# A change to a kernel

A Trainium2 kernel in Tile for eight cores. Each change is traced through the code before it is run; then its result is given, and at the end why.

## The inputs

From the reference program:

~~~python
kernel_name = 'mk_seq_postln_d1_jaxref_r8_f10af3'
~~~

The reference program's inputs, by name, type and shape, before any split over the cores:

~~~text
L0_attn_x: bfloat16 [4, 512, 128]
L0_attn_W_qkv: bfloat16 [384, 128]
L0_attn_W_out: bfloat16 [128, 128]
L0_ffn_gate_w: bfloat16 [64, 128]
L0_ffn_gate_bias: bfloat16 [64]
L0_ffn_Wg: bfloat16 [64, 88, 128]
L0_ffn_Wu: bfloat16 [64, 88, 128]
L0_ffn_Wd: bfloat16 [64, 128, 88]
L0_ffn_Sg: bfloat16 [176, 128]
L0_ffn_Su: bfloat16 [176, 128]
L0_ffn_Sd: bfloat16 [128, 176]
~~~

## The kernel

This version passes the check below.

~~~python
import numpy as np
import ml_dtypes
import concourse.bass as bass
from concourse import mybir
F32 = mybir.dt.float32
BF = mybir.dt.bfloat16
F16 = mybir.dt.float16
ACT = mybir.ActivationFunctionType
ALU = mybir.AluOpType
CORES = ("core_a", "core_b", "hbm")
SC = 0.0625
DEN_MIN = 1e-6 * (8.0 ** 0.5) * SC
def input_shard_spec():
    return {
        "L0_attn_x": (("core_a", "core_b"), None, None),
        "L0_ffn_Wg": (CORES, None, None),
        "L0_ffn_Wu": (CORES, None, None),
        "L0_ffn_Wd": (CORES, None, None),
        "L0_ffn_Sg": (CORES, None),
        "L0_ffn_Su": (CORES, None),
        "L0_ffn_Sd": (None, CORES),
    }
def _tables():
    p = np.arange(128)
    causal = (p[:, None] <= p[None, :]) * SC
    head = (p[:, None] // 8 == np.arange(16)[None, :]) * SC
    blk = np.repeat(head[:, :, None], 9, axis=2).reshape(128, 144)
    jm = (p[:, None] // 8 % 4 == np.arange(4)[None, :]).astype(np.float32)
    fl = np.tile(np.array([[0.0, 1.0]], np.float32), (128, 1))
    c32 = np.concatenate([jm, fl], axis=1).astype(np.float32)
    tab = np.concatenate([causal.astype(np.float16), blk.astype(np.float16),
                          np.ascontiguousarray(c32).view(np.float16)], axis=1)
    e2 = np.zeros((65, 8, 128))
    for c in range(8):
        for r in range(120):
            e2[8 * c + r % 8, c, r] = 1.0
        e2[64, c, 120:] = 1.0
    return np.ascontiguousarray(tab), e2.reshape(65, 1024).astype(ml_dtypes.bfloat16)
def kernel(tc, ins, outs):
    nc = tc.nc
    PE, DVE, ACTE, POOL, SP = nc.tensor, nc.vector, nc.scalar, nc.gpsimd, nc.sync
    ins = {k: v[tuple(slice(None) for _ in v.shape)] for k, v in ins.items()}
    out = outs[0][:, :, :]
    tab_np, e2_np = _tables()
    tab_d = nc.inline_tensor(tab_np, "ctab")
    e2_d = nc.inline_tensor(e2_np, "e2tab")
    x_d = ins["L0_attn_x"]
    from contextlib import ExitStack
    with ExitStack() as es:
        cst = es.enter_context(tc.sbuf_pool(name="cst", bufs=1))
        wk = es.enter_context(tc.sbuf_pool(name="wk", bufs=1))
        rot = es.enter_context(tc.sbuf_pool(name="rot", bufs=6))
        ps = es.enter_context(tc.psum_pool(name="ps", bufs=7))
        pacc = es.enter_context(tc.psum_pool(name="pacc", bufs=1))
        def bank(dt=F32):
            return ps.tile([128, 512 if dt == F32 else 1024], dt, name="bank", tag="bank")
        wA = wk.tile([128, 8, 1152], BF, name="wA")
        wB = wk.tile([128, 8, 1152], BF, name="wB")
        every = wk.tile([128, 8, 256], BF, name="every")
        cc = es.enter_context(tc.collective(replica_groups=[list(range(8))],
                                            shared_outs=[wA[:], wB[:], every[:]], sems=3))
        es.enter_context(tc.manual_schedule())
        def send(k, dst, src):
            n = cc.remote_dma_broadcast_einops(dst[:], src, remote_sem=cc.sems[k], repeat="R p f -> S p R f")
            cc.wait_inc(cc.sems[k], n, acquire=[dst[:]])
        xs = wk.tile([128, 4, 128], BF, name="xs")
        wq = wk.tile([128, 3, 128], BF, name="wq")
        natG = wk.tile([128, 768], BF, name="natG")
        natU = wk.tile([128, 768], BF, name="natU")
        natD = wk.tile([128, 768], BF, name="natD")
        tab = cst.tile([128, 284], F16, name="tab")
        wo = wk.tile([128, 128], BF, name="wo")
        gw = wk.tile([64, 128], BF, name="gw")
        gbias = cst.tile([128, 64], BF, name="gbias")
        e2 = cst.tile([65, 8, 128], BF, name="e2")
        SP.dma_start(out=xs[:], in_=x_d[0].rearrange("(c p) e -> p c e", p=128))
        ACTE.dma_start(out=wq[:], in_=ins["L0_attn_W_qkv"].rearrange("(s o) e -> o s e", o=128))
        DVE.memset(natG[96:128, :], 0.0)
        DVE.memset(natU[96:128, :], 0.0)
        DVE.memset(natD[:], 0.0)
        gu = []
        for nat, w, s in ((natG, "L0_ffn_Wg", "L0_ffn_Sg"), (natU, "L0_ffn_Wu", "L0_ffn_Su")):
            W = ins[w].rearrange("e i h -> e (i h)")
            S = ins[s].rearrange("i h -> (i h)")
            gu.append([(nat[0:112, :], W[:, 0:14 * 768].rearrange("e (i f) -> i e f", i=14)),
                       (nat[112:120, 0:512], W[:, 14 * 768:88 * 128]),
                       (nat[120:123, :], S[0:3 * 768].rearrange("(r f) -> r f", r=3)),
                       (nat[123:124, 0:512], S[3 * 768:22 * 128].rearrange("(r f) -> r f", r=1))])
        for k in range(4):
            SP.dma_start(out=gu[0][k][0], in_=gu[0][k][1])
            ACTE.dma_start(out=gu[1][k][0], in_=gu[1][k][1])
            if k == 0:
                SP.dma_start(out=tab[:], in_=tab_d[:, :])
        SP.dma_start(out=wo[:], in_=ins["L0_attn_W_out"])
        SP.dma_start(out=gw[:], in_=ins["L0_ffn_gate_w"])
        SP.dma_start(out=gbias[:], in_=ins["L0_ffn_gate_bias"].partition_broadcast(128))
        SP.dma_start(out=e2[:], in_=e2_d[:, :].rearrange("k (c r) -> k c r", c=8))
        ACTE.preload_act_table(ACT.Exp)
        idb = cst.tile([128, 128], BF, name="idb")
        idh = cst.tile([128, 128], F16, name="idh")
        idf = cst.tile([128, 128], F32, name="idf")
        neg = cst.tile([128, 128], BF, name="neg")
        def ident(t):
            POOL.memset(t[:], 0.0)
            POOL.affine_select(out=t[:], in_=t[:], compare_op=ALU.not_equal, fill=1.0,
                               base=0, pattern=[[-1, 128]], channel_multiplier=1)
        ident(idb)
        nD = natD[:].rearrange("h (e i) -> h e i", e=8)
        POOL.dma_start(out=nD[:, :, 0:88], in_=ins["L0_ffn_Wd"].rearrange("e h i -> h e i"))
        POOL.dma_start(out=nD[:, 0:3, 90:96], in_=ins["L0_ffn_Sd"][:, 0:18].rearrange("h (r t) -> h r t", t=6))
        POOL.dma_start(out=nD[:, 3, 90:94], in_=ins["L0_ffn_Sd"][:, 18:22])
        POOL.memset(neg[:], 0.0)
        POOL.affine_select(out=neg[:], in_=neg[:], compare_op=ALU.is_ge, fill=-1.0e30,
                           base=0, pattern=[[1, 128]], channel_multiplier=-1)
        POOL.tensor_copy(idh[:], idb[:])
        ident(idf)
        ones = cst.tile([1, 128], BF, name="ones")
        mone = cst.tile([128, 1], F32, name="mone")
        V = wk.tile([128, 4, 16, 9], F16, name="V")
        DVE.memset(ones[:], 1.0)
        DVE.memset(mone[:], -1.0)
        DVE.memset(V[:, :, :, 8:9], 1.0)
        one512 = ones[:].unsqueeze(1).to_broadcast([1, 4, 128])
        one256 = ones[:].unsqueeze(1).to_broadcast([1, 2, 128])
        half_pe = PE.partition_id() % 2
        half_dv = DVE.partition_id() % 2
        xT = wk.tile([128, 512], BF, name="xT")
        wqT = wk.tile([128, 384], BF, name="wqT")
        pb = bank(BF)
        for c in range(4):
            PE.transpose(pb[:, c * 128:(c + 1) * 128], xs[:, c, :], idb[:])
        DVE.tensor_copy(xT[:], pb[:, 0:512])
        pb = bank(BF)
        for c in range(3):
            PE.transpose(pb[:, c * 128:(c + 1) * 128], wq[:, c, :], idb[:])
        ACTE.copy(wqT[:], pb[:, 0:384])
        own = xT[:, bass.ds(half_pe * 256, 256)]
        pqk = bank()
        PE.matmul(pqk[:].rearrange("p (a b) -> p a b", b=128), lhsT=ones[:], rhs=one512, start=True, stop=False,
                  skip_group_check=True)
        PE.matmul(pqk[:, 0:256], lhsT=wqT[:, 0:128], rhs=own, start=False, stop=False, skip_group_check=True)
        PE.matmul(pqk[:, 256:512], lhsT=wqT[:, 128:256], rhs=own, start=False, stop=True, skip_group_check=True)
        qkT = wk.tile([128, 512], F16, name="qkT")
        eqk = wk.tile([128, 512], F32, name="eqk")
        ACTE.activation(eqk[:], pqk[:], ACT.Exp, bias=mone[:])
        DVE.scalar_tensor_tensor(qkT[:], eqk[:], 1.0, pqk[:], op0=ALU.min, op1=ALU.max)
        jm = tab[:, 272:280].bitcast(F32)
        fl = tab[:, 280:284].bitcast(F32)
        qx = wk.tile([128, 4, 256], F16, name="qx")
        for j in range(4):
            eng = DVE if j < 2 else POOL
            eng.tensor_scalar(qx[:, j, :], qkT[:, 0:256], jm[:, j:j + 1], None, op0=ALU.mult)
        K = wk.tile([128, 4, 128], F16, name="K")
        for g in (1, 0):
            pkv = bank()
            for c in range(2):
                if g == 0:
                    lt = xT[:, c * 128:(c + 1) * 128]
                else:
                    lt = xT[:, bass.ds(half_pe * 256 + c * 128, 128)]
                PE.matmul(pkv[:, c * 256:(c + 1) * 256], lhsT=lt, rhs=wqT[:, 128:384], start=(c == 0), stop=False,
                          skip_group_check=True)
                PE.matmul(pkv[:, c * 256:c * 256 + 128], lhsT=ones[:], rhs=ones[:],
                          start=False, stop=(c == 1), skip_group_check=True)
            pv = pkv[:].rearrange("p (c s d) -> p c s d", c=2, s=2)
            ek = rot.tile([128, 2, 128], F32, name="ek")
            ACTE.activation(ek[:], pv[:, :, 0, :], ACT.Exp, bias=mone[:])
            DVE.scalar_tensor_tensor(K[:, 2 * g:2 * g + 2, :], ek[:], 1.0, pv[:, :, 0, :], op0=ALU.min, op1=ALU.max)
            ACTE.copy(V[:, 2 * g:2 * g + 2, :, 0:8], pv[:, :, 1, :].rearrange("p c (h d) -> p c h d", h=16))
        ACTE.preload_act_table(ACT.Silu)
        mineA = wk.tile([128, 3, 384], BF, name="mineA")
        mineB = wk.tile([128, 3, 384], BF, name="mineB")
        def wtrans(w, nat):
            pb = bank(BF)
            for t in range(6):
                if w < 2:
                    src = nat[:, t * 128:(t + 1) * 128]
                else:
                    src = natP[:, t, :]
                PE.transpose(pb[:, t * 128:(t + 1) * 128], src, idb[:])
            return pb
        att = [wk.tile([128, 4, 4, 128], F16, name=f"att{c}") for c in range(2)]
        causal4 = tab[:, 0:128].unsqueeze(1).to_broadcast([128, 4, 128])
        neg4 = neg[:].unsqueeze(1).to_broadcast([128, 4, 128])
        def scores(c, r):
            on_act = r % 2 == 1
            pa = bank()
            pa3 = pa[:].rearrange("p (j l) -> p j l", j=4)
            if on_act:
                PE.matmul(pa3, lhsT=idb[:], rhs=neg4, start=True, stop=False)
            PE.matmul(pa3, lhsT=qkT[32 * r:32 * r + 32, 256 + c * 128:256 + (c + 1) * 128],
                      rhs=qx[32 * r:32 * r + 32, :, c * 128:(c + 1) * 128], start=not on_act, stop=True)
            if on_act:
                ACTE.activation(att[c][:, r], pa3, ACT.Relu, scale=SC)
            else:
                DVE.tensor_tensor(att[c][:, r], pa3, causal4, op=ALU.mult)
        natP = wk.tile([128, 6, 128], BF, name="natP")
        for a in (0, 3):
            POOL.tensor_copy(natP[:, a:a + 3, :].rearrange("h t (i e) -> h t i e", e=8),
                             natD[:].rearrange("h (e i t) -> h t i e", e=8, t=6)[:, a:a + 3])
        pG = wtrans(0, natG)
        ACTE.copy(mineA[:, 0], pG[:, 0:384])
        pU = wtrans(1, natU)
        ACTE.copy(mineA[:, 1], pU[:, 0:384])
        pD = wtrans(2, natD)
        ACTE.copy(mineA[:, 2], pD[:, 0:384])
        send(0, wA, mineA[:].rearrange("p w f -> p (w f)"))
        for r in range(4):
            scores(0, r)
        DVE.tensor_copy(mineB[:, 0], pG[:, 384:768])
        DVE.tensor_copy(mineB[:, 1], pU[:, 384:768])
        DVE.tensor_copy(mineB[:, 2], pD[:, 384:768])
        send(1, wB, mineB[:].rearrange("p w f -> p (w f)"))
        flag = cst.tile([128, 1], F32, name="flag")
        DVE.tensor_copy(flag[:], fl[:, bass.ds(half_dv, 1)])
        smask = cst.tile([128, 288], F16, name="smask")
        DVE.tensor_scalar(smask[:, 0:144], tab[:, 128:272], flag[:], None, op0=ALU.mult)
        DVE.tensor_copy(smask[:, 144:288], tab[:, 128:272])
        pS = bank()
        Vf = V[:].rearrange("p c h d -> p c (h d)")
        PE.matmul(pS[:, 0:144], lhsT=K[:, 0, :], rhs=Vf[:, 0, :], start=True, stop=False, skip_group_check=True)
        PE.matmul(pS[:, 0:144], lhsT=K[:, 1, :], rhs=Vf[:, 1, :], start=False, stop=False, skip_group_check=True)
        PE.matmul(pS[:, 144:288], lhsT=K[:, 2, :], rhs=Vf[:, 2, :], start=False, stop=True, skip_group_check=True)
        S = wk.tile([128, 288], F16, name="S")
        DVE.tensor_tensor(S[:], pS[:, 0:288], smask[:], op=ALU.mult)
        for r in range(4):
            scores(1, r)
        pb = bank(BF)
        PE.transpose(pb[:, 0:128], wo[:], idb[:])
        PE.transpose(pb[:, 128:192], gw[:], idb[0:64, 0:64])
        woT = wk.tile([128, 128], F16, name="woT")
        gwT = wk.tile([128, 64], F32, name="gwT")
        ACTE.copy(woT[:], pb[:, 0:128])
        ACTE.copy(gwT[:], pb[:, 128:192])
        pn = bank()
        for c in range(2):
            qc = qkT[:, c * 128:(c + 1) * 128]
            po = pn[:, c * 144:(c + 1) * 144]
            PE.matmul(po, lhsT=qc, rhs=S[:, 0:144], start=(c == 0), stop=False, skip_group_check=True)
            if c == 1:
                PE.matmul(po, lhsT=qc, rhs=S[:, 144:288], start=False, stop=False, skip_group_check=True)
            for h in range(16):
                PE.matmul(po[:, h * 9:(h + 1) * 9], lhsT=att[c][:, h // 4, h % 4, :], rhs=V[:, 2 + c, h, :],
                          start=False, stop=(h == 15 and c == 1), skip_group_check=True)
        pnv = pn[:, 0:288].rearrange("p (g d) -> p g d", d=9)
        rden = wk.tile([128, 32], F32, name="rden")
        DVE.tensor_scalar(rden[:], pnv[:, :, 8], DEN_MIN, None, op0=ALU.max)
        DVE.reciprocal(rden[:], rden[:])
        ao = wk.tile([128, 2, 128], F16, name="ao")
        DVE.tensor_tensor(ao[:].rearrange("p c (h d) -> p (c h) d", d=8), pnv[:, :, 0:8],
                          rden[:].unsqueeze(2).to_broadcast([128, 32, 8]), op=ALU.mult)
        pb = ps.tile([128, 1024], F16, name="bank16", tag="bank")
        for c in range(2):
            PE.transpose(pb[:, c * 128:(c + 1) * 128], ao[:, c, :], idh[:])
        aoT = wk.tile([128, 256], F16, name="aoT")
        DVE.tensor_copy(aoT[:], pb[:, 0:256])
        py = bank()
        for c in range(2):
            PE.matmul(py[:, c * 128:(c + 1) * 128], lhsT=aoT[:, c * 128:(c + 1) * 128], rhs=woT[:],
                      start=True, stop=True)
        mhalf = cst.tile([128, 2], F32, name="mhalf")
        POOL.memset(mhalf[:], -0.5)
        def layernorm(y, dst, nm):
            st = wk.tile([128, 2, 6], F32, name=nm + "st")
            mv = wk.tile([128, 2, 2], F32, name=nm + "mv")
            for c in range(2):
                DVE.bn_stats(st[:, c, :], y[c])
            for c in range(2):
                DVE.bn_aggr(mv[:, c, :], st[:, c, :])
            rs = wk.tile([128, 2], F32, name=nm + "rs")
            DVE.tensor_scalar(rs[:], mv[:, :, 1], 1e-5, None, op0=ALU.add)
            POOL.tensor_tensor(rs[:], rs[:], mhalf[:], op=ALU.pow)
            for c in range(2):
                DVE.tensor_scalar(dst[:, c, :], y[c], mv[:, c, 0:1], rs[:, c:c + 1],
                                  op0=ALU.subtract, op1=ALU.mult)
        y1 = wk.tile([128, 2, 128], F32, name="y1")
        DVE.tensor_tensor(y1[:], py[:, 0:256].rearrange("p (c e) -> p c e", c=2),
                          xs[:, bass.ds(half_dv * 2, 2), :], op=ALU.add)
        x1 = wk.tile([128, 2, 128], F32, name="x1")
        layernorm([y1[:, 0, :], y1[:, 1, :]], x1, "n1")
        pf = bank()
        for c in range(2):
            PE.transpose(pf[:, c * 128:(c + 1) * 128], x1[:, c, :], idf[:])
        xb = wk.tile([128, 256], BF, name="xb")
        xf = wk.tile([128, 256], F32, name="xf")
        ACTE.copy(xb[:], pf[:, 0:256])
        DVE.tensor_copy(xf[:], pf[:, 0:256])
        pO = pacc.tile([128, 256], F32, name="pO")
        pairs = []
        for buf in (wA, wB):
            tl = [(c, t) for c in range(8) for t in range(3)]
            for k in range(0, 24, 2):
                pairs.append((buf[:].rearrange("p c (w t r) -> p c w t r", w=3, t=3), tl[k:k + 2]))
        n = len(pairs)
        ms = wk.tile([128, n, 512], BF, name="ms")
        rwx = wk.tile([128, 8, 256], BF, name="rwx")
        gu_banks = {}
        def gu_mm(i):
            W, tl = pairs[i]
            pg, pu = bank(), bank()
            for w, pp in ((0, pg), (1, pu)):
                for k, (c, t) in enumerate(tl):
                    PE.matmul(pp[:, k * 256:(k + 1) * 256], lhsT=W[:, c, w, t, :], rhs=xb[:], start=True, stop=True)
            gu_banks[i] = (pg, pu)
        def act_part(i, evac):
            pg, pu = gu_banks[i]
            s = rot.tile([128, 512], BF, name="s")
            ACTE.activation(s[:], pg[:], ACT.Silu)
            u = pu
            if evac:
                u = rot.tile([128, 512], BF, name="u")
                ACTE.copy(u[:], pu[:])
            gu_banks[i] = (s, u)
        def mul_part(i, eng):
            s, u = gu_banks.pop(i)
            eng.tensor_tensor(ms[:, i, :], s[:], u[:], op=ALU.mult)
        hs = {}
        def hh_part(i, eng):
            W, tl = pairs[i]
            c0, c1 = tl[0][0], tl[1][0]
            hh = rot.tile([128, 2, 256], BF, name="hh")
            r2 = rwx[:, c0, :].unsqueeze(1).to_broadcast([128, 2, 256]) if c0 == c1 else rwx[:, c0:c1 + 1, :]
            eng.tensor_tensor(hh[:], ms[:, i, :].rearrange("p (k t) -> p k t", k=2), r2, op=ALU.mult)
            hs[i] = hh
        def down(i):
            W, tl = pairs[i]
            hh = hs.pop(i)
            for k, (c, t) in enumerate(tl):
                hv = hh[:, k, :].rearrange("p (t b) -> p b t", b=2)
                for b in range(2):
                    PE.matmul(pO[:, b * 128:(b + 1) * 128], lhsT=hv[:, b, :], rhs=W[:, c, 2, t, :],
                              start=False, stop=(i == n - 1 and k == 1 and b == 1), skip_group_check=True)
        pl = bank()
        sc = wk.tile([128, 2, 64], F32, name="sc")
        th = wk.tile([128, 2, 64], F32, name="th")
        gb2 = cst.tile([128, 64], F32, name="gb2")
        sf = wk.tile([128, 2, 64], F32, name="sf")
        m8 = wk.tile([128, 16, 8], F32, name="m8")
        gs = wk.tile([128, 2, 8], F32, name="gs")
        g8 = wk.tile([128, 2, 8], F32, name="g8")
        gr = wk.tile([128, 2, 8], F32, name="gr")
        mk = wk.tile([128, 2, 64], F32, name="mk")
        t8 = wk.tile([128, 2, 8], F32, name="t8")
        tr = wk.tile([128, 2, 64], F32, name="tr")
        sel = wk.tile([128, 2, 64], F32, name="sel")
        ws = wk.tile([128, 2], F32, name="ws")
        rw = wk.tile([128, 2, 64], BF, name="rw")
        rwT = wk.tile([65, 256], BF, name="rwT")
        POOL.memset(rwT[64:65, :], 1.0)
        sfg = sf[:].rearrange("p c (g e) -> p (c g) e", e=8)
        def r_router():
            for c in range(2):
                PE.matmul(pl[:, c * 64:(c + 1) * 64], lhsT=xf[:, c * 128:(c + 1) * 128], rhs=gwT[:],
                          start=True, stop=True)
            for b in range(2):
                PE.matmul(pO[:, b * 128:(b + 1) * 128], lhsT=xf[:].rearrange("p (t b) -> p b t", b=2)[:, b, :],
                          rhs=idf[:], start=(b == 0), stop=False, skip_group_check=True)
            ACTE.activation(th[:], pl[:, 0:128].rearrange("p (c e) -> p c e", c=2), ACT.Tanh, scale=0.5)
        def r0():
            DVE.tensor_scalar(sc[:], th[:], 0.5, 0.5, op0=ALU.mult, op1=ALU.add)
            DVE.tensor_tensor(sf[:], sc[:], gbias[:].unsqueeze(1).to_broadcast([128, 2, 64]), op=ALU.add)
        def r1():
            for g in range(16):
                DVE.max(out=m8[:, g, :], in_=sfg[:, g, :])
        def r2():
            DVE.tensor_tensor(gs[:].rearrange("p c g -> p (c g)"), m8[:, :, 0], m8[:, :, 1], op=ALU.add)
        def r3():
            for c in range(2):
                DVE.max(out=g8[:, c, :], in_=gs[:, c, :])
        def r4():
            DVE.memset(g8[:, :, 4:8], -3.0e38)
            for c in range(2):
                DVE.match_replace(out=gr[:, c, :], in_to_replace=g8[:, c, :], in_values=gs[:, c, :],
                                  imm_value=-1.0e38)
        def r5():
            DVE.scalar_tensor_tensor(mk[:].rearrange("p c (g e) -> p (c g) e", e=8),
                                     gr[:].rearrange("p c g -> p (c g)").unsqueeze(2).to_broadcast([128, 16, 8]),
                                     -1.0e38, sfg, op0=ALU.is_equal, op1=ALU.mult)
        def r6():
            for c in range(2):
                DVE.max(out=t8[:, c, :], in_=mk[:, c, :])
        def r7():
            for c in range(2):
                DVE.match_replace(out=tr[:, c, :], in_to_replace=t8[:, c, :], in_values=mk[:, c, :],
                                  imm_value=-1.0e38)
        def r8():
            for c in range(2):
                DVE.scalar_tensor_tensor(sel[:, c, :], tr[:, c, :], -1.0e38, sc[:, c, :], op0=ALU.is_equal,
                                         op1=ALU.mult, accum_out=ws[:, c:c + 1])
        def r9():
            DVE.tensor_scalar(ws[:], ws[:], 1e-20, None, op0=ALU.add)
        def r10():
            DVE.reciprocal(ws[:], ws[:])
        def r11():
            for c in range(2):
                DVE.tensor_scalar(rw[:, c, :], sel[:, c, :], ws[:, c:c + 1], 2.5, op0=ALU.mult, op1=ALU.mult)
        def r12():
            pb = bank(BF)
            for c in range(2):
                PE.transpose(pb[0:64, c * 128:(c + 1) * 128], rw[:, c, :], idb[:])
            DVE.tensor_copy(rwT[0:64, :], pb[0:64, 0:256])
        def r13(q):
            pe = bank()
            for k in range(2):
                PE.matmul(pe[:, k * 256:(k + 1) * 256], lhsT=e2[:, 2 * q + k, :], rhs=rwT[:], start=True, stop=True)
            (ACTE.copy if q % 2 else DVE.tensor_copy)(rwx[:, 2 * q:2 * q + 2, :].rearrange("p c t -> p (c t)"), pe[:])
        gu_mm(0)
        r_router()
        act_part(0, True)
        mul_part(0, POOL)
        r0()
        steps = [[r1, r2], [r3, r4], [r5, r6], [r7, r8], [r9, r10, r11]]
        for i in range(1, 6):
            gu_mm(i)
            act_part(i, True)
            mul_part(i, POOL)
            for f in steps[i - 1]:
                f()
        gu_mm(6)
        act_part(6, False)
        r12()
        gu_mm(7)
        act_part(7, False)
        mul_part(6, DVE)
        for q in range(4):
            r13(q)
        mul_part(7, DVE)
        done = 0
        for i in range(8, n):
            gu_mm(i)
            ev = i % 2 == 0
            act_part(i, ev)
            mul_part(i, DVE)
            for _ in range(2 if done + 2 < i else 1):
                if done < i - 1:
                    hh_part(done, POOL if done % 2 == 0 else DVE)
                    down(done)
                    done += 1
        while done < n:
            hh_part(done, DVE)
            down(done)
            done += 1
        fin = wk.tile([128, 2, 128], BF, name="fin")
        layernorm([pO[:, 0:128], pO[:, 128:256]], fin, "n2")
        send(2, every, fin[:].rearrange("p c e -> p (c e)"))
        of = out.rearrange("b t e -> (b t) e").rearrange("(r p b) e -> p r (b e)", r=8, b=2)
        SP.dma_start(out=of, in_=every[:])
~~~

## The check

Each version is built for the chip and then run in the instruction-level simulator with its race detector on. The run must end, and the outputs must be finite and agree with the reference within bounds. A version can fail by a data race, a semaphore race, a deadlock, NaN or inf, wrong values, a read of memory that it has not written, or a refusal by the build. The simulator fills memory that was never written with NaN and refuses most reads of bytes that still belong to an earlier tile. Tile gives a tile its slot at its first write; tiles of one tag take their slots in the order in which the code first writes them, while other ready work may be reordered; a deadlock over slots is found when the kernel is built. The race detector takes semaphore waits and drains, with what follows from them, as order. Queue order serves between TensorE's matmuls and transposes, except in the row-tile case below; on another engine it does not order a compute instruction's write after an earlier compute instruction's read, whatever the distance. It also counts as data races, when nothing orders them, two engines on one PSUM bank and 32-partition quadrant, reads included; two matmuls from different row tiles of one tiling mode into one bank and quadrant; and two Pool instructions in which different Q7 cores both read or both write the same 16 partitions, the cores being counted from each operand's start partition. A wait on an engine's compute instruction covers its earlier compute instructions. Most reads of SBUF or PSUM bytes last written under another tensor's name are refused, padding included.

## Change 1, to the kernel above

~~~diff
--- before.py
+++ after.py
@@ -54,11 +54,12 @@
         pacc = es.enter_context(tc.psum_pool(name="pacc", bufs=1))
         def bank(dt=F32):
             return ps.tile([128, 512 if dt == F32 else 1024], dt, name="bank", tag="bank")
-        wA = wk.tile([128, 8, 1152], BF, name="wA")
-        wB = wk.tile([128, 8, 1152], BF, name="wB")
+        wA = wk.tile([128, 8, 768], BF, name="wA")
+        wB = wk.tile([128, 8, 768], BF, name="wB")
+        wD = wk.tile([128, 8, 768], BF, name="wD")
         every = wk.tile([128, 8, 256], BF, name="every")
         cc = es.enter_context(tc.collective(replica_groups=[list(range(8))],
-                                            shared_outs=[wA[:], wB[:], every[:]], sems=3))
+                                            shared_outs=[wA[:], wD[:], wB[:], every[:]], sems=4))
         es.enter_context(tc.manual_schedule())
         def send(k, dst, src):
             n = cc.remote_dma_broadcast_einops(dst[:], src, remote_sem=cc.sems[k], repeat="R p f -> S p R f")
@@ -73,7 +74,7 @@
         gw = wk.tile([64, 128], BF, name="gw")
         gbias = cst.tile([128, 64], BF, name="gbias")
         e2 = cst.tile([65, 8, 128], BF, name="e2")
-        SP.dma_start(out=xs[:], in_=x_d[0].rearrange("(c p) e -> p c e", p=128))
+        SP.dma_start(out=xs[:], in_=x_d[0].rearrange("(p c) e -> p c e", p=128))
         ACTE.dma_start(out=wq[:], in_=ins["L0_attn_W_qkv"].rearrange("(s o) e -> o s e", o=128))
         DVE.memset(natG[96:128, :], 0.0)
         DVE.memset(natU[96:128, :], 0.0)
@@ -86,16 +87,21 @@
                        (nat[112:120, 0:512], W[:, 14 * 768:88 * 128]),
                        (nat[120:123, :], S[0:3 * 768].rearrange("(r f) -> r f", r=3)),
                        (nat[123:124, 0:512], S[3 * 768:22 * 128].rearrange("(r f) -> r f", r=1))])
-        for k in range(4):
-            SP.dma_start(out=gu[0][k][0], in_=gu[0][k][1])
-            ACTE.dma_start(out=gu[1][k][0], in_=gu[1][k][1])
-            if k == 0:
-                SP.dma_start(out=tab[:], in_=tab_d[:, :])
+        def ld(eng, w, k):
+            eng.dma_start(out=gu[w][k][0], in_=gu[w][k][1])
+        ld(ACTE, 1, 0)
+        ACTE.preload_act_table(ACT.Exp)
+        ld(SP, 0, 0)
+        SP.dma_start(out=tab[:], in_=tab_d[:, :])
+        ld(SP, 0, 1)
+        ld(SP, 1, 1)
+        for w in range(2):
+            for k in (2, 3):
+                ld(SP, w, k)
         SP.dma_start(out=wo[:], in_=ins["L0_attn_W_out"])
         SP.dma_start(out=gw[:], in_=ins["L0_ffn_gate_w"])
         SP.dma_start(out=gbias[:], in_=ins["L0_ffn_gate_bias"].partition_broadcast(128))
         SP.dma_start(out=e2[:], in_=e2_d[:, :].rearrange("k (c r) -> k c r", c=8))
-        ACTE.preload_act_table(ACT.Exp)
         idb = cst.tile([128, 128], BF, name="idb")
         idh = cst.tile([128, 128], F16, name="idh")
         idf = cst.tile([128, 128], F32, name="idf")
@@ -122,19 +128,21 @@
         DVE.memset(V[:, :, :, 8:9], 1.0)
         one512 = ones[:].unsqueeze(1).to_broadcast([1, 4, 128])
         one256 = ones[:].unsqueeze(1).to_broadcast([1, 2, 128])
-        half_pe = PE.partition_id() % 2
         half_dv = DVE.partition_id() % 2
-        xT = wk.tile([128, 512], BF, name="xT")
         wqT = wk.tile([128, 384], BF, name="wqT")
         pb = bank(BF)
         for c in range(4):
             PE.transpose(pb[:, c * 128:(c + 1) * 128], xs[:, c, :], idb[:])
-        DVE.tensor_copy(xT[:], pb[:, 0:512])
+        pbt = pb[:, 0:512].rearrange("p (c t) -> p t c", c=4)
+        xo = wk.tile([128, 256], BF, name="xo")
+        xp = wk.tile([128, 256], BF, name="xp")
+        DVE.tensor_copy(xo[:].rearrange("p (t c) -> p t c", c=4), pbt[:, bass.ds(half_dv * 64, 64), :])
+        DVE.tensor_copy(xp[:].rearrange("p (t c) -> p t c", c=4), pbt[:, 0:64, :])
         pb = bank(BF)
         for c in range(3):
             PE.transpose(pb[:, c * 128:(c + 1) * 128], wq[:, c, :], idb[:])
         ACTE.copy(wqT[:], pb[:, 0:384])
-        own = xT[:, bass.ds(half_pe * 256, 256)]
+        own = xo[:]
         pqk = bank()
         PE.matmul(pqk[:].rearrange("p (a b) -> p a b", b=128), lhsT=ones[:], rhs=one512, start=True, stop=False,
                   skip_group_check=True)
@@ -148,16 +156,15 @@
         fl = tab[:, 280:284].bitcast(F32)
         qx = wk.tile([128, 4, 256], F16, name="qx")
         for j in range(4):
-            eng = DVE if j < 2 else POOL
-            eng.tensor_scalar(qx[:, j, :], qkT[:, 0:256], jm[:, j:j + 1], None, op0=ALU.mult)
+            if j < 2:
+                DVE.tensor_scalar(qx[:, j, :], qkT[:, 0:256], jm[:, j:j + 1], None, op0=ALU.mult)
+            else:
+                ACTE.activation(qx[:, j, :], qkT[:, 0:256], ACT.Copy, scale=jm[:, j:j + 1])
         K = wk.tile([128, 4, 128], F16, name="K")
         for g in (1, 0):
             pkv = bank()
             for c in range(2):
-                if g == 0:
-                    lt = xT[:, c * 128:(c + 1) * 128]
-                else:
-                    lt = xT[:, bass.ds(half_pe * 256 + c * 128, 128)]
+                lt = (xp, xo)[g][:, c * 128:(c + 1) * 128]
                 PE.matmul(pkv[:, c * 256:(c + 1) * 256], lhsT=lt, rhs=wqT[:, 128:384], start=(c == 0), stop=False,
                           skip_group_check=True)
                 PE.matmul(pkv[:, c * 256:c * 256 + 128], lhsT=ones[:], rhs=ones[:],
@@ -167,9 +174,7 @@
             ACTE.activation(ek[:], pv[:, :, 0, :], ACT.Exp, bias=mone[:])
             DVE.scalar_tensor_tensor(K[:, 2 * g:2 * g + 2, :], ek[:], 1.0, pv[:, :, 0, :], op0=ALU.min, op1=ALU.max)
             ACTE.copy(V[:, 2 * g:2 * g + 2, :, 0:8], pv[:, :, 1, :].rearrange("p c (h d) -> p c h d", h=16))
-        ACTE.preload_act_table(ACT.Silu)
-        mineA = wk.tile([128, 3, 384], BF, name="mineA")
-        mineB = wk.tile([128, 3, 384], BF, name="mineB")
+        mines = [wk.tile([128, 768], BF, name=f"mine{k}") for k in range(3)]
         def wtrans(w, nat):
             pb = bank(BF)
             for t in range(6):
@@ -182,12 +187,15 @@
         att = [wk.tile([128, 4, 4, 128], F16, name=f"att{c}") for c in range(2)]
         causal4 = tab[:, 0:128].unsqueeze(1).to_broadcast([128, 4, 128])
         neg4 = neg[:].unsqueeze(1).to_broadcast([128, 4, 128])
+        sbanks = {}
+        def premask(c, r):
+            pa = bank()
+            PE.matmul(pa[:].rearrange("p (j l) -> p j l", j=4), lhsT=idb[:], rhs=neg4, start=True, stop=False)
+            sbanks[c, r] = pa
         def scores(c, r):
-            on_act = r % 2 == 1
-            pa = bank()
+            on_act = (c, r) in sbanks
+            pa = sbanks[c, r] if on_act else bank()
             pa3 = pa[:].rearrange("p (j l) -> p j l", j=4)
-            if on_act:
-                PE.matmul(pa3, lhsT=idb[:], rhs=neg4, start=True, stop=False)
             PE.matmul(pa3, lhsT=qkT[32 * r:32 * r + 32, 256 + c * 128:256 + (c + 1) * 128],
                       rhs=qx[32 * r:32 * r + 32, :, c * 128:(c + 1) * 128], start=not on_act, stop=True)
             if on_act:
@@ -198,19 +206,29 @@
         for a in (0, 3):
             POOL.tensor_copy(natP[:, a:a + 3, :].rearrange("h t (i e) -> h t i e", e=8),
                              natD[:].rearrange("h (e i t) -> h t i e", e=8, t=6)[:, a:a + 3])
+        premask(0, 1)
+        premask(0, 3)
         pG = wtrans(0, natG)
-        ACTE.copy(mineA[:, 0], pG[:, 0:384])
+        scores(0, 0)
+        scores(0, 1)
+        scores(0, 2)
+        scores(0, 3)
         pU = wtrans(1, natU)
-        ACTE.copy(mineA[:, 1], pU[:, 0:384])
+        ACTE.copy(mines[0][:, 0:384], pG[:, 0:384])
+        DVE.tensor_copy(mines[0][:, 384:768], pU[:, 0:384])
+        send(0, wA, mines[0][:])
+        premask(1, 1)
+        premask(1, 3)
+        scores(1, 0)
+        scores(1, 1)
         pD = wtrans(2, natD)
-        ACTE.copy(mineA[:, 2], pD[:, 0:384])
-        send(0, wA, mineA[:].rearrange("p w f -> p (w f)"))
-        for r in range(4):
-            scores(0, r)
-        DVE.tensor_copy(mineB[:, 0], pG[:, 384:768])
-        DVE.tensor_copy(mineB[:, 1], pU[:, 384:768])
-        DVE.tensor_copy(mineB[:, 2], pD[:, 384:768])
-        send(1, wB, mineB[:].rearrange("p w f -> p (w f)"))
+        DVE.tensor_copy(mines[1][:], pD[:, 0:768])
+        send(1, wD, mines[1][:])
+        scores(1, 2)
+        scores(1, 3)
+        ACTE.copy(mines[2][:, 0:384], pG[:, 384:768])
+        ACTE.copy(mines[2][:, 384:768], pU[:, 384:768])
+        send(2, wB, mines[2][:])
         flag = cst.tile([128, 1], F32, name="flag")
         DVE.tensor_copy(flag[:], fl[:, bass.ds(half_dv, 1)])
         smask = cst.tile([128, 288], F16, name="smask")
@@ -223,8 +241,6 @@
         PE.matmul(pS[:, 144:288], lhsT=K[:, 2, :], rhs=Vf[:, 2, :], start=False, stop=True, skip_group_check=True)
         S = wk.tile([128, 288], F16, name="S")
         DVE.tensor_tensor(S[:], pS[:, 0:288], smask[:], op=ALU.mult)
-        for r in range(4):
-            scores(1, r)
         pb = bank(BF)
         PE.transpose(pb[:, 0:128], wo[:], idb[:])
         PE.transpose(pb[:, 128:192], gw[:], idb[0:64, 0:64])
@@ -242,6 +258,11 @@
             for h in range(16):
                 PE.matmul(po[:, h * 9:(h + 1) * 9], lhsT=att[c][:, h // 4, h % 4, :], rhs=V[:, 2 + c, h, :],
                           start=False, stop=(h == 15 and c == 1), skip_group_check=True)
+        py = bank()
+        for c in range(2):
+            PE.matmul(py[:, c * 128:(c + 1) * 128], lhsT=xo[:, c * 128:(c + 1) * 128], rhs=idb[:],
+                      start=(c == 0), stop=False, skip_group_check=True)
+        ACTE.preload_act_table(ACT.Silu)
         pnv = pn[:, 0:288].rearrange("p (g d) -> p g d", d=9)
         rden = wk.tile([128, 32], F32, name="rden")
         DVE.tensor_scalar(rden[:], pnv[:, :, 8], DEN_MIN, None, op0=ALU.max)
@@ -254,10 +275,9 @@
             PE.transpose(pb[:, c * 128:(c + 1) * 128], ao[:, c, :], idh[:])
         aoT = wk.tile([128, 256], F16, name="aoT")
         DVE.tensor_copy(aoT[:], pb[:, 0:256])
-        py = bank()
         for c in range(2):
             PE.matmul(py[:, c * 128:(c + 1) * 128], lhsT=aoT[:, c * 128:(c + 1) * 128], rhs=woT[:],
-                      start=True, stop=True)
+                      start=False, stop=(c == 1), skip_group_check=True)
         mhalf = cst.tile([128, 2], F32, name="mhalf")
         POOL.memset(mhalf[:], -0.5)
         def layernorm(y, dst, nm):
@@ -273,11 +293,8 @@
             for c in range(2):
                 DVE.tensor_scalar(dst[:, c, :], y[c], mv[:, c, 0:1], rs[:, c:c + 1],
                                   op0=ALU.subtract, op1=ALU.mult)
-        y1 = wk.tile([128, 2, 128], F32, name="y1")
-        DVE.tensor_tensor(y1[:], py[:, 0:256].rearrange("p (c e) -> p c e", c=2),
-                          xs[:, bass.ds(half_dv * 2, 2), :], op=ALU.add)
         x1 = wk.tile([128, 2, 128], F32, name="x1")
-        layernorm([y1[:, 0, :], y1[:, 1, :]], x1, "n1")
+        layernorm([py[:, 0:128], py[:, 128:256]], x1, "n1")
         pf = bank()
         for c in range(2):
             PE.transpose(pf[:, c * 128:(c + 1) * 128], x1[:, c, :], idf[:])
@@ -290,13 +307,14 @@
         for buf in (wA, wB):
             tl = [(c, t) for c in range(8) for t in range(3)]
             for k in range(0, 24, 2):
-                pairs.append((buf[:].rearrange("p c (w t r) -> p c w t r", w=3, t=3), tl[k:k + 2]))
+                pairs.append((buf[:].rearrange("p c (w t r) -> p c w t r", w=2, t=3), tl[k:k + 2],
+                              0 if buf is wA else 3))
         n = len(pairs)
         ms = wk.tile([128, n, 512], BF, name="ms")
         rwx = wk.tile([128, 8, 256], BF, name="rwx")
         gu_banks = {}
         def gu_mm(i):
-            W, tl = pairs[i]
+            W, tl, tb = pairs[i]
             pg, pu = bank(), bank()
             for w, pp in ((0, pg), (1, pu)):
                 for k, (c, t) in enumerate(tl):
@@ -316,19 +334,19 @@
             eng.tensor_tensor(ms[:, i, :], s[:], u[:], op=ALU.mult)
         hs = {}
         def hh_part(i, eng):
-            W, tl = pairs[i]
+            W, tl, tb = pairs[i]
             c0, c1 = tl[0][0], tl[1][0]
             hh = rot.tile([128, 2, 256], BF, name="hh")
             r2 = rwx[:, c0, :].unsqueeze(1).to_broadcast([128, 2, 256]) if c0 == c1 else rwx[:, c0:c1 + 1, :]
             eng.tensor_tensor(hh[:], ms[:, i, :].rearrange("p (k t) -> p k t", k=2), r2, op=ALU.mult)
             hs[i] = hh
         def down(i):
-            W, tl = pairs[i]
+            W, tl, tb = pairs[i]
             hh = hs.pop(i)
             for k, (c, t) in enumerate(tl):
                 hv = hh[:, k, :].rearrange("p (t b) -> p b t", b=2)
                 for b in range(2):
-                    PE.matmul(pO[:, b * 128:(b + 1) * 128], lhsT=hv[:, b, :], rhs=W[:, c, 2, t, :],
+                    PE.matmul(pO[:, b * 128:(b + 1) * 128], lhsT=hv[:, b, :], rhs=wD[:, c, (tb + t) * 128:(tb + t + 1) * 128],
                               start=False, stop=(i == n - 1 and k == 1 and b == 1), skip_group_check=True)
         pl = bank()
         sc = wk.tile([128, 2, 64], F32, name="sc")
@@ -404,42 +422,49 @@
             for k in range(2):
                 PE.matmul(pe[:, k * 256:(k + 1) * 256], lhsT=e2[:, 2 * q + k, :], rhs=rwT[:], start=True, stop=True)
             (ACTE.copy if q % 2 else DVE.tensor_copy)(rwx[:, 2 * q:2 * q + 2, :].rearrange("p c t -> p (c t)"), pe[:])
+        EARLY = 9
         gu_mm(0)
         r_router()
         act_part(0, True)
         mul_part(0, POOL)
-        r0()
-        steps = [[r1, r2], [r3, r4], [r5, r6], [r7, r8], [r9, r10, r11]]
-        for i in range(1, 6):
+        steps = {1: [r0, r1], 2: [r2, r3, r4], 3: [r5, r6], 4: [r7, r8], 5: [r9, r10], 6: [r11]}
+        for i in range(1, EARLY):
             gu_mm(i)
-            act_part(i, True)
-            mul_part(i, POOL)
-            for f in steps[i - 1]:
+            if i == 7:
+                r12()
+            y = i < 6
+            act_part(i, y)
+            for f in steps.get(i, []):
                 f()
-        gu_mm(6)
-        act_part(6, False)
-        r12()
-        gu_mm(7)
-        act_part(7, False)
-        mul_part(6, DVE)
+            mul_part(i, POOL if y else DVE)
         for q in range(4):
             r13(q)
-        mul_part(7, DVE)
-        done = 0
-        for i in range(8, n):
+        done, sent, have = 0, 0, EARLY
+        def hh_some(k):
+            nonlocal done
+            for _ in range(k):
+                if done < have:
+                    hh_part(done, POOL if done % 3 == 2 else DVE)
+                    done += 1
+        hh_some(1)
+        for i in range(EARLY, n):
             gu_mm(i)
-            ev = i % 2 == 0
-            act_part(i, ev)
+            while sent < done - 1:
+                down(sent)
+                sent += 1
+            act_part(i, i % 2 == 0)
+            hh_some(1)
             mul_part(i, DVE)
-            for _ in range(2 if done + 2 < i else 1):
-                if done < i - 1:
-                    hh_part(done, POOL if done % 2 == 0 else DVE)
-                    down(done)
-                    done += 1
+            have = i + 1
+            hh_some(1 if i % 3 else 0)
         while done < n:
-            hh_part(done, DVE)
-            down(done)
-            done += 1
+            hh_some(2)
+            while sent < done - 1:
+                down(sent)
+                sent += 1
+        while sent < n:
+            down(sent)
+            sent += 1
         fin = wk.tile([128, 2, 128], BF, name="fin")
         layernorm([pO[:, 0:128], pO[:, 128:256]], fin, "n2")
         send(2, every, fin[:].rearrange("p c e -> p (c e)"))
~~~

### Trace

1. Hunks in the diff's order.
 - `wA`, `wB` shrink to `[128, 8, 768]`; `wD` is added; `shared_outs` has four tensors; `sems=4`.
 - The `xs` load uses `(p c)` instead of `(c p)`.
 - Weight loads move among the SP and ACTE queues; the Exp preload moves up.
 - `xT` and `half_pe` go; `xo` and `xp` come, filled by DVE from PSUM, `xo` with a register offset.
 - Two of four `qx` slices move from POOL to ACTE.
 - `mines[0..2]` replace `mineA` and `mineB`.
 - `premask` splits off the mask matmul; scores interleave with transposes and three sends on `cc.sems[0]`, `[1]`, `[2]`.
 - `py` is seeded with `xo` through `idb`; `y1` goes; the layernorm reads PSUM.
 - `pairs` gains a tile base; `down` reads `wD`.
 - The main loop is rescheduled with `EARLY = 9`. The last line, `send(2, every, ...)`, is unchanged.

2. Token order. With `(p c)`, `xs[p, c]` is token 4p+c, so `pb` column c*128+p holds token 4p+c. `pbt` is indexed (t, c), and `xo` column 4t+c takes t from `half_dv * 64`. For half 1, t=0, c=3 the source is column 3*128+64, which is token 259, and it lands in `xo` column 3, own token 3. `xp` takes t 0..63, tokens 0..255. Order is natural; K, V and q see what they saw before.

3. Is `qx` legal on ACTE? `ACTE.activation(qx[:, j, :], qkT[:, 0:256], ACT.Copy, scale=jm[:, j:j + 1])` has a `[128,1]` fp32 scale in SBUF and an SBUF output. The Trainium skill's ScalarE page allows a per-partition pointer scale and states that copy is in every table set.

4. `premask`: `start=True, stop=False` writes -1e30 or 0 over the whole bank. Then `scores(0, 1)` has `on_act` true, so `start=False`, and it adds in the same bank. `neg` and `idb` are POOL results written earlier in the code. For r = 0 and 2 no entry exists in `sbanks`, so a fresh bank with `start=True` is used.

5. Slots of tag `bank` (7). Does `pD` wait for a bank that only later work frees? `pG` and `pU` stay live until the `mines[2]` copies, which follow `scores(1, 3)`. When `pD` is first written, the live ones are `pG`, `pU`, P13, and at most P11 and s10: five. `pD` makes six, `scores(1, 2)` at most seven. Slots come from a pool of free ones, so `pD` need not get `pG`'s slot, and earlier banks such as s00 are released by readers already issued. No cycle appears.

6. `py`: the c=0 seed has `start=True` and clears the bank's bits; c=1 has `start=False`, finds clear bits and overwrites columns 128..255. The `woT` matmuls then add. The result is `x + y` in fp32, what `y1` held. `bn_stats` and `tensor_scalar` each read one PSUM tensor on DVE, which is allowed.

7. Weights. `mines[0]` is G then U tiles 0..2, `mines[2]` G and U tiles 3..5, matching `w=2, t=3`. `mines[1]` is `pD[:, 0:768]`; `down` reads `(tb + t) * 128` with tb 0 or 3, last slice 640..768. Space: three 12,288-byte buffers equal the two of 18,432 bytes before.

8. Main loop. i=1: `r0, r1`; i=6: `r11`; i=7: `r12` after `gu_mm(7)`, so `rw` is ready. `r13` runs before the first `hh_part`. At i=9 `done`=1, `sent`=0, no down; `hh_some(1)` gives 2, and 9 % 3 = 0 adds none. At i=10 one down, then up to two more: `done`=4, `sent`=1, three `hh` live of six. At the tail two more are made before downs, at most five live. `stop` falls at i=23. Every pair is sent down once.

9. Semaphores. `send` does `remote_sem=cc.sems[k]` and `cc.wait_inc(cc.sems[k], n, acquire=[dst[:]])`. Uses: `send(0, wA)`, `send(1, wD)`, `send(2, wB, mines[2][:])`, and at the end `send(2, every, ...)`. In the old code k was 0, 1, 2 for three distinct buffers. Now index 2 serves `wB` and `every`, and `cc.sems[3]` is never used.

10. Can an increment for `every` arrive at a core that still waits for `wB`? Core Y sends `every` after its own `fin`, which needs `wB` from all eight at Y. Core X's wait needs the eight copies at X. Suppose Z's copy to Y has landed and Z's copy to X has not. Y finishes, broadcasts `every`, and raises X's `sems[2]`. X's wait for n is then met by Y's second increment in place of Z's first, and X reads `wB` rows of Z too early.

11. Does any line order X's wait before Y's second send? Y depends on X having sent `wB`, not on X having received. X's send comes from `mines[2]`, issued without its own receive. No printed barrier or acknowledgement lies between. The Trainium skill's DMA page warns of exactly this arithmetic: when two transfers in flight share a semaphore, early completions of one can fill the count awaited for the other.

12. Does a cumulative threshold in `wait_inc` help? If the second wait asks for 2n, that wait is sound, but the first at n still accepts either kind of increment.

13. Weighing. Layout, PSUM accumulation, slots and weight indices trace through. The shared `cc.sems[2]` is an ordering hole present in the program on every schedule, visible to a race detector even if timing is kind and values come out right. The early read of `wB` would be a consequence of it. The forecast is a semaphore race on the wait for `wB`, met by increments of the final broadcast.

Verdict before the run: it fails with a semaphore race (chance of passing: 5 in 100).

### Result

The version failed with a semaphore race.

~~~text
concourse.bass_interp.WorkerRaceCondition: Worker process crashed during simulation: 1 (exit code 1), 2 (exit code 1), 3 (exit code 1), 4 (exit code 1), 5 (exit code 1), 6 (exit code 1), 7 (exit code 1), 8 (exit code 1)
Worker 1 raised bass_rust.SemaphoreRace: core 4 (I-859) increments semaphore 103:collective_2_88 from 18 to 20 and is ordered neither after PE (I-1448)'s wait for it >= 16 nor after core 0 (I-288) (incremented it to 2), core 3 (I-288) (incremented it to 4), core 5 (I-288) (incremented it to 6), core 1 (I-288) (incremented it to 8), core 6 (I-288) (incremented it to 10), core 2 (I-288) (incremented it to 12), core 7 (I-288) (incremented it to 14), core 4 (I-288) (incremented it to 16), which that wait counted: on hardware it may land first and be what that wait saw instead.
(The other workers' errors are in this exception's `raised`, and on stderr.)
~~~

## Trying a fix

Steps 9 to 11 found this fault. `send(2, every, ...)` reuses the semaphore of `send(2, wB, ...)`: core 4's I-859 raises semaphore 103 from 18 to 20, while PE's I-1448 waits for 16, the sum of eight I-288 sends of 2. `cc.sems[3]` stays unused.

~~~diff
--- before.py
+++ after.py
@@ -468,5 +468,5 @@
         fin = wk.tile([128, 2, 128], BF, name="fin")
         layernorm([pO[:, 0:128], pO[:, 128:256]], fin, "n2")
-        send(2, every, fin[:].rearrange("p c e -> p (c e)"))
+        send(3, every, fin[:].rearrange("p c e -> p (c e)"))
         of = out.rearrange("b t e -> (b t) e").rearrange("(r p b) e -> p r (b e)", r=8, b=2)
         SP.dma_start(out=of, in_=every[:])
~~~

Each of the four semaphores now serves one broadcast into one buffer, so no later increment can stand in for one that a wait counts. `sems=4` already provides index 3, and buffers, slots and order stay as they were. The remaining risk is a second fault that the crash hid, such as a data race between engines on one PSUM bank or wrong values; steps 2, 5, 6 and 8 hold on recount, which makes that unlikely. Chance of passing: 88 in 100.

The patched version passed the check.

The pass confirms that a slot of its own for `every` removes the race, and that no second fault lay behind it for the check. It says nothing of a chip, where the patched version was not run. The patch cures the fault for the check, adds no wait and gives up no part of the change. No other two sends share a slot. The forecast's "steps 2, 5, 6 and 8 hold on recount" is wrong for step 8: its "at most five live" should be three.

## Why change 1 failed

The rule is the detector's: a remote increment must be ordered after the wait, or after the increments which that wait counted. Having received all of `wB` orders a sender after its peers' sends, not after their arrival at another receiver. Before the change, the three broadcasts used slots 0, 1 and 2, one each, so no later broadcast raised a slot that an earlier wait used.

On a chip. By the code and the pages harm to the result on a chip is not ruled out (not run).

The trace in hindsight. The forecast was right. Steps 9 to 11 decided it.

Step 10 leaves a condition unsaid in "X's wait for n is then met by Y's second increment": each sender adds 2 towards 16, so one increment of 2 replaces Z's missing 2 only if the other seven have landed. The early read that it goes on to draw was shown by no run; the message reports missing order, which the detector does whether the increment lands before or after the wait.

Step 8 is false in "two more are made before downs, at most five live". At i=22 `done` becomes 23 with `sent` 20, three live; i=23 first sends two down and then makes the last `hh`, so `while done < n` makes none and at most three are ever live.

The first result bears out steps 9 and 11, and of step 10 the missing order alone. Step 5's slot count rests on how free slots are handed out; the pass of the patched version shows that the build finds no deadlock.

To carry over. When a change inserts a broadcast and renumbers semaphore slots, list every `send` with its slot and buffer, the unchanged last ones too, and check that no two broadcasts share a slot unless something orders the later one's remote increments after the earlier wait on each receiver, or after the increments which that wait counted.
